# A change to a kernel

A Trainium2 kernel in Tile for eight cores. Each change is traced through the code before it is run; then its result is given, and at the end why.

## The inputs

From the reference program:

~~~python
kernel_name = 'mk_conv_seq_d2_conv_nchw512_956cf8'
~~~

The reference program's inputs, by name, type and shape, before any split over the cores:

~~~text
x: bfloat16 [8, 512, 32, 32]
L0_conv_Wq: bfloat16 [512, 512]
L0_conv_bq: bfloat16 [512]
L0_conv_Wk: bfloat16 [512, 512]
L0_conv_bk: bfloat16 [512]
L0_conv_Wv: bfloat16 [512, 512]
L0_conv_bv: bfloat16 [512]
L0_conv_Wo: bfloat16 [512, 512]
L0_conv_bo: bfloat16 [512]
L0_conv_gamma: bfloat16 [512]
L0_conv_beta: bfloat16 [512]
L1_conv_gamma: bfloat16 [512]
L1_conv_beta: bfloat16 [512]
L1_conv_wq: bfloat16 [512, 512]
L1_conv_bq: bfloat16 [512]
L1_conv_wk: bfloat16 [512, 512]
L1_conv_bk: bfloat16 [512]
L1_conv_wv: bfloat16 [512, 512]
L1_conv_bv: bfloat16 [512]
L1_conv_wp: bfloat16 [512, 512]
L1_conv_bp: bfloat16 [512]
~~~

## The kernel

This version passes the check below.

~~~python
from concourse import bass, mybir
from concourse.kernels.custom_comms.mesh import tile_mesh_allgather_device
from concourse.masks import make_identity
from concourse.replica_groups import get_dma_mask_from_physical, logical_to_physical_core_id
BF = mybir.dt.bfloat16
F32 = mybir.dt.float32
AF = mybir.ActivationFunctionType
ALU = mybir.AluOpType
ENG = mybir.EngineType
AX = mybir.AxisListType
P = 128
C = 512
N = 1024
CC = 4
NH = 8
HD = 64
EPS = 1e-5
SAFE = 64.0
GS = 2
GROUPS = [list(range(8))]
BLOCKS = [(0, 256), (256, 256), (512, 256), (768, 256)]
PIECES = [(0, 0, 4), (1, 0, 4), (2, 0, 2), (2, 2, 4), (3, 0, 1), (3, 1, 2), (3, 2, 3), (3, 3, 4)]
def input_shard_spec():
    return {"x": (("core_a", "core_b", "hbm"), None, None, None)}
def kernel(tc, ins, outs):
    nc = tc.nc
    out_v = outs[0].rearrange("r (a p) h w -> p (r a) (h w)", p=P)
    out_r = outs[0].rearrange("r (a p) h w -> p r a (h w)", p=P)
    x_v = ins["x"][0].rearrange("(a p) h w -> p a (h w)", p=P)
    def nat(name):
        return ins[name].rearrange("(a p) c -> p a c", p=P)
    with (
        tc.sbuf_pool(name="keep", bufs=1) as keep,
        tc.sbuf_pool(name="small", bufs=4) as small,
        tc.psum_pool(name="pss", bufs=3) as pss,
        tc.psum_pool(name="psm", bufs=2) as psm,
        tc.manual_schedule(engines={ENG.PE, ENG.Activation}),
    ):
        def s_tile():
            return pss.tile([P, 2, 512], F32, name="s")
        def m_tile(shape, dt=F32):
            return psm.tile(shape, dt, name="m", tag="m")
        xs = keep.tile([P, CC, N], BF, name="xs")
        qT = [keep.tile([P, N], BF, name=f"qT{p}") for p in range(4)]
        kT = [keep.tile([P, N], BF, name=f"kT{p}") for p in range(4)]
        V = keep.tile([P, 8, NH, HD + 1], BF, name="V")
        WoT = keep.tile([P, CC, C], BF, name="WoT")
        MT = keep.tile([P, CC, C], BF, name="MT")
        WpT = keep.tile([P, CC, C], BF, name="WpT")
        x1 = keep.tile([P, CC, N], BF, name="x1")
        cols = keep.tile([P, 40], F32, name="cols")
        colsb = keep.tile([P, 40], BF, name="colsb")
        idn = keep.tile([P, P], BF, name="idn")
        onesc = keep.tile([P, P], BF, name="onesc")
        ones = keep.tile([P, P], BF, name="ones")
        gmat = keep.tile([P, P], F32, name="gmat")
        nhalf = keep.tile([P, CC], F32, name="nhalf")
        hmat = keep.tile([P, P], F32, name="hmat")
        onesf = keep.tile([P, P], F32, name="onesf")
        idnf = keep.tile([P, P], F32, name="idnf")
        okc = keep.tile([P, 4], F32, name="okc")
        bq2 = keep.tile([P, CC], F32, name="bq2")
        bv2 = keep.tile([P, CC], F32, name="bv2")
        bv2b = keep.tile([P, CC], BF, name="bv2b")
        bo2 = keep.tile([P, CC], F32, name="bo2")
        u1 = keep.tile([P, CC], F32, name="u1")
        bp2 = keep.tile([P, CC], F32, name="bp2")
        A1 = keep.tile([P, CC], F32, name="A1")
        B1 = keep.tile([P, CC], F32, name="B1")
        VEC = ["L0_conv_gamma", "L0_conv_beta", "L0_conv_bq", "L0_conv_bv", "L0_conv_bo", "L1_conv_gamma", "L1_conv_beta", "L1_conv_bq", "L1_conv_bv", "L1_conv_bp"]
        ix = {n: i * 4 for i, n in enumerate(VEC)}
        def col(name, a):
            return cols[:, ix[name] + a: ix[name] + a + 1]
        def colb(name, a):
            return colsb[:, ix[name] + a: ix[name] + a + 1]
        def gn_affine(pool, gps):
            gam = cols[:, ix["L1_conv_gamma"]:ix["L1_conv_gamma"] + 4].unsqueeze(2)
            bet = cols[:, ix["L1_conv_beta"]:ix["L1_conv_beta"] + 4].unsqueeze(2)
            gs = pool.tile([P, CC, 2], F32, name="gs")
            nc.vector.tensor_copy(gs[:], gps[:])
            gv = pool.tile([P, CC, 1], F32, name="gv")
            m3 = pool.tile([P, CC, 1], F32, name="m3")
            nc.vector.tensor_tensor(m3[:], gs[:, :, 0:1], gs[:, :, 0:1], ALU.mult)
            nc.vector.scalar_tensor_tensor(gv[:], gs[:, :, 1:2], EPS, m3[:], op0=ALU.add, op1=ALU.subtract)
            nc.gpsimd.tensor_tensor(gv[:], gv[:], nhalf[:].unsqueeze(2), ALU.pow)
            nc.vector.scalar_tensor_tensor(m3[:], gs[:, :, 0:1], -1.0, gam, op0=ALU.mult, op1=ALU.mult)
            nc.vector.tensor_tensor(A1[:].unsqueeze(2), gv[:], gam, ALU.mult)
            nc.vector.tensor_tensor(m3[:], m3[:], gv[:], ALU.mult)
            nc.vector.tensor_tensor(B1[:].unsqueeze(2), m3[:], bet, ALU.add)
        with tc.sbuf_pool(name="l0", bufs=1) as l0, tc.sbuf_pool(name="ptp", bufs=4) as ptp:
            WqT = l0.tile([P, CC, C], BF, name="WqT")
            WkT = l0.tile([P, CC, C], BF, name="WkT")
            WvT = l0.tile([P, CC, C], BF, name="WvT")
            wv1 = l0.tile([P, CC, C], BF, name="wv1")
            wp1T = l0.tile([P, CC, C], BF, name="wp1T")
            wq1 = l0.tile([P, CC, C], BF, name="wq1")
            wk1 = l0.tile([P, CC, C], BF, name="wk1")
            xn = l0.tile([P, CC, N], BF, name="xn")
            o_sb = [l0.tile([P, 8, P], BF, name=f"o{p}") for p in range(4)]
            oT = [l0.tile([P, N], BF, name=f"oT{p}") for p in range(4)]
            vta = l0.tile([12, P], BF, name="vta")
            vtb = l0.tile([28, P], BF, name="vtb")
            def vec_load(i):
                t, j = (vta, i) if i < 3 else (vtb, i - 3)
                nc.sync.dma_start(out=t[4 * j:4 * j + 4, :], in_=ins[VEC[i]].rearrange("(a p) -> a p", p=P))
            for c in range(CC):
                nc.sync.dma_start(out=xs[:, c, :], in_=x_v[:, c, :])
            for i in range(3):
                vec_load(i)
            nc.sync.dma_start(out=wq1[:], in_=nat("L1_conv_wq"))
            nc.sync.dma_start(out=wk1[:], in_=nat("L1_conv_wk"))
            nc.sync.dma_start_transpose(out=WqT[:], in_=ins["L0_conv_Wq"][:, :])
            nc.sync.dma_start_transpose(out=WkT[:], in_=ins["L0_conv_Wk"][:, :])
            nc.sync.dma_start_transpose(out=WvT[:], in_=ins["L0_conv_Wv"][:, :])
            for i in range(3, len(VEC)):
                vec_load(i)
            nc.sync.dma_start_transpose(out=WoT[:], in_=ins["L0_conv_Wo"][:, :])
            nc.sync.dma_start_transpose(out=wp1T[:], in_=ins["L1_conv_wp"][:, :])
            nc.sync.dma_start(out=wv1[:], in_=nat("L1_conv_wv"))
            nc.vector.memset(onesc[:], 1.0 / C)
            warm = l0.tile([P, 512], BF, name="warm")
            nc.vector.memset(warm[:], 0.0)
            nc.vector.memset(ones[:], 1.0)
            nc.vector.memset(nhalf[:], -0.5)
            epst = l0.tile([P, 1], F32, name="epst")
            nc.vector.memset(epst[:], EPS)
            lnw = l0.tile([P, 1], F32, name="lnw")
            nc.scalar.activation(lnw[:], epst[:], AF.Ln)
            def warm_pe(k):
                w = s_tile()
                for i in range(k):
                    nc.tensor.matmul(w[:, i % 2, :], onesc[:], warm[:], start=True, stop=True)
            make_identity(nc, idn[:])
            nc.vector.memset(gmat[:], 1.0 / 16)
            g3 = gmat[:].rearrange("p (g i) -> p g i", i=16)
            nc.gpsimd.affine_select(out=g3, in_=g3, compare_op=ALU.is_ge, fill=0.0, base=0,
                                    pattern=[[-16, 8], [0, 16]], channel_multiplier=1)
            nc.gpsimd.affine_select(out=g3, in_=g3, compare_op=ALU.is_ge, fill=0.0, base=15,
                                    pattern=[[16, 8], [0, 16]], channel_multiplier=-1)
            nc.vector.memset(hmat[:], 0.0)
            nc.vector.memset(onesf[:], 1.0)
            nc.gpsimd.tensor_copy(idnf[:], idn[:])
            for j in range(2):
                nc.vector.memset(hmat[j * HD:(j + 1) * HD, j * HD:(j + 1) * HD], HD ** -0.5)
            nc.vector.memset(V[:, :, :, HD:HD + 1], 1.0)
            sq = l0.tile([P, CC, N], BF, name="sq")
            warm_pe(6)
            mean_ps, ex2_ps = s_tile(), s_tile()
            for c in range(CC):
                nc.vector.tensor_tensor(sq[:, c, :], xs[:, c, :], xs[:, c, :], ALU.mult)
            def stat_mm(ps, src, c):
                for h in range(2):
                    nc.tensor.matmul(ps[:, h, :], onesc[:], src[:, c, h * 512:(h + 1) * 512],
                                     start=(c == 0), stop=(c == CC - 1))
            for ps, src, c in ((mean_ps, xs, 0), (ex2_ps, sq, 0), (mean_ps, xs, 1), (mean_ps, xs, 2), (ex2_ps, sq, 1),
                               (mean_ps, xs, 3), (ex2_ps, sq, 2), (ex2_ps, sq, 3)):
                stat_mm(ps, src, c)
            def vec_cols(t, o, n):
                m = m_tile([P, n], BF)
                nc.tensor.transpose(m[:], t[:], idn[0:n, 0:n])
                nc.vector.tensor_copy(cols[:, o:o + n], m[:])
                nc.vector.tensor_copy(colsb[:, o:o + n], m[:])
            vec_cols(vta, 0, 12)
            warm_pe(6)
            mean = l0.tile([P, N], BF, name="mean")
            msq = l0.tile([P, 2, 512], F32, name="msq")
            var = [l0.tile([P, 512], F32, name=f"var{h}") for h in range(2)]
            rstd = [l0.tile([P, 512], BF, name=f"rstd{h}") for h in range(2)]
            for h in range(2):
                nc.scalar.activation(msq[:, h, :], mean_ps[:, h, :], AF.Square)
            for h in range(2):
                nc.scalar.copy(mean[:, h * 512:(h + 1) * 512], mean_ps[:, h, :])
            for h in range(2):
                nc.vector.scalar_tensor_tensor(var[h][:], ex2_ps[:, h, :], 0.0, msq[:, h, :],
                                               op0=ALU.max, op1=ALU.subtract)
                nc.vector.tensor_scalar(var[h][:], var[h][:], 0.0, None, op0=ALU.max)
            for h in range(2):
                nc.scalar.activation(var[h][:], var[h][:], AF.Ln, bias=epst[:])
            for h in range(2):
                nc.scalar.activation(rstd[h][:], var[h][:], AF.Exp, scale=-0.5)
            for h in range(2):
                sl = slice(h * 512, (h + 1) * 512)
                for c in range(CC):
                    (nc.vector, nc.gpsimd)[h].tensor_tensor(xn[:, c, sl], xs[:, c, sl], mean[:, sl], ALU.subtract)
                    nc.vector.tensor_scalar(xn[:, c, sl], xn[:, c, sl], col("L0_conv_gamma", c), None, op0=ALU.mult)
                for c in range(CC):
                    nc.vector.tensor_tensor(xn[:, c, sl], xn[:, c, sl], rstd[h][:], ALU.mult)
            gm = {}
            kS = sq
            def qk_quantum(p, which, h):
                w, dst = ((WqT, qT), (WkT, kT))[which]
                m = m_tile([P, 512])
                for c in range(CC):
                    nc.tensor.matmul(m[:], w[:, c, p * P:(p + 1) * P], xn[:, c, h * 512:(h + 1) * 512],
                                     start=(c == 0), stop=(c == CC - 1))
                if p == 0 and which == 0:
                    nc.scalar.activation(dst[p][:, h * 512:(h + 1) * 512], m[:], AF.Identity, bias=bq2[:, p:p + 1])
                elif p == 0:
                    nc.scalar.copy(dst[p][:, h * 512:(h + 1) * 512], m[:])
                elif which == 0:
                    nc.vector.tensor_scalar(dst[p][:, h * 512:(h + 1) * 512], m[:], bq2[:, p:p + 1], None, op0=ALU.add)
                else:
                    nc.vector.tensor_copy(dst[p][:, h * 512:(h + 1) * 512], m[:])
                if h == 0:
                    gm[p, which] = small.tile([P, 2], F32, name=f"gm{which}")
                nc.vector.tensor_reduce(gm[p, which][:, h:h + 1], dst[p][:, h * 512:(h + 1) * 512], axis=AX.X,
                                        op=ALU.max, apply_absolute_value=True)
            def guard(p):
                gq, gk = gm[p, 0], gm[p, 1]
                mq = small.tile([P, 1], F32, name="mq")
                nc.vector.tensor_tensor(mq[:], gq[:, 0:1], gq[:, 1:2], ALU.max)
                prod = small.tile([P, 1], F32, name="prod")
                nc.vector.tensor_scalar(prod[:], gk[:, 0:1], gk[:, 1:2], mq[:], op0=ALU.max, op1=ALU.mult)
                m = m_tile([P, 1])
                nc.tensor.matmul(m[:], hmat[:], prod[:], start=True, stop=True)
                nc.vector.tensor_scalar(okc[:, p:p + 1], m[:], SAFE, None, op0=ALU.is_le)
                for h in range(2):
                    nc.vector.tensor_scalar(kS[:, p, h * 512:(h + 1) * 512], kT[p][:, h * 512:(h + 1) * 512],
                                            okc[:, p:p + 1], None, op0=ALU.mult)
            def v_quantum(nt):
                m = m_tile([P, 512])
                for c in range(CC):
                    nc.tensor.matmul(m[:], xn[:, c, nt * P:(nt + 1) * P], WvT[:, c, :],
                                     start=(c == 0), stop=(c == CC - 1))
                nc.vector.tensor_copy(V[:, nt, :, 0:HD], m[:].rearrange("p (h d) -> p h d", d=HD))
            PT = {}
            def s_unit_mm(p, h, kt):
                s = s_tile()
                for j in range(2):
                    nc.tensor.matmul(s[:, j, :], kS[j * HD:(j + 1) * HD, p, kt * P:(kt + 1) * P],
                                     qT[p][j * HD:(j + 1) * HD, h * 512:(h + 1) * 512], start=True, stop=True)
                return s
            def s_unit_exp(s, p, h, kt):
                if (p, h) not in PT:
                    PT[p, h] = ptp.tile([P, 8, 2, 512], BF, name="PT")
                nc.scalar.activation(PT[p, h][:, kt, :, :], s[:], AF.Exp, scale=HD ** -0.5)
            def pv_quantum(p, h, j):
                m = m_tile([P, 4, HD + 1])
                for qt in range(4):
                    for kt in range(8):
                        nc.tensor.matmul(m[:, qt, :], PT[p, h][:, kt, j, qt * P:(qt + 1) * P],
                                         V[:, kt, 2 * p + j, :], start=(kt == 0), stop=(kt == 7))
                rd = small.tile([P, 4, 1], F32, name="rd")
                nc.vector.reciprocal(rd[:], m[:, :, HD:HD + 1])
                nc.vector.tensor_tensor(o_sb[p][:, h * 4:(h + 1) * 4, j * HD:(j + 1) * HD], m[:, :, 0:HD],
                                        rd[:].to_broadcast([P, 4, HD]), ALU.mult)
            def t_quantum(p, h):
                m = m_tile([P, 4, P], BF)
                for qt in range(4):
                    nc.tensor.transpose(m[:, qt, :], o_sb[p][:, h * 4 + qt, :], idn[:])
                nc.vector.tensor_copy(oT[p][:, h * 512:(h + 1) * 512], m[:].rearrange("p a b -> p (a b)"))
            def fold2(dst, lhs, rhs, c0):
                m = s_tile()
                for i in range(2):
                    c = c0 + i
                    for a in range(CC):
                        nc.tensor.matmul(m[:, i, :], lhs[:, a, c * P:(c + 1) * P], rhs[:, a, :],
                                         start=(a == 0), stop=(a == CC - 1))
                nc.scalar.copy(dst[:, c0:c0 + 2, :], m[:])
            def bias_fold(dst, w, vec, add):
                m = m_tile([P, CC])
                for oc in range(CC):
                    for a in range(CC):
                        nc.tensor.matmul(m[:, oc:oc + 1], w[:, a, oc * P:(oc + 1) * P],
                                         vec[:, a:a + 1] if isinstance(vec, bass.AP) else colb(vec, a),
                                         start=(a == 0), stop=(a == CC - 1))
                if add is None:
                    nc.vector.tensor_copy(dst[:], m[:])
                else:
                    nc.vector.tensor_tensor(dst[:], m[:], cols[:, ix[add]:ix[add] + 4], ALU.add)
            def qk_fill(p):
                return [lambda p=p, w=w, h=h: qk_quantum(p, w, h) for h in range(2) for w in range(2)]
            def v_fill(lo, hi):
                return [lambda nt=nt: v_quantum(nt) for nt in range(lo, hi)]
            def pv_fill(p, h):
                return [lambda p=p, h=h, j=j: pv_quantum(p, h, j) for j in range(2)]
            def t_fill(p, h):
                return [lambda p=p, h=h: t_quantum(p, h)]
            fold2(MT, wq1, wk1, 0)
            bias_fold(bq2, WqT, "L0_conv_beta", "L0_conv_bq")
            qk_quantum(0, 0, 0)
            qk_quantum(0, 1, 0)
            v_quantum(0)
            qk_quantum(0, 1, 1)
            qk_quantum(0, 0, 1)
            for nt in range(1, 4):
                v_quantum(nt)
            guard(0)
            v_quantum(4)
            fills = []
            def at(pos, f):
                fills.append((pos, f))
            def gd(p):
                return lambda: guard(p)
            f = qk_fill(1)
            v = v_fill(5, 8)
            c = pv_fill(0, 0)
            for pos, q in ((2, v[0]), (4, f[0]), (4, f[1]), (6, f[2]), (8, f[3]), (8, v[1]), (10, v[2]), (12, c[0]),
                           (12, gd(1)), (14, c[1]), (16, lambda: vec_cols(vtb, 12, 28))):
                at(pos, q)
            for p in (1, 2):
                f, b_, c = qk_fill(p + 1), pv_fill(p - 1, 1), pv_fill(p, 0)
                for pos, q in ((2, t_fill(p - 1, 0)[0]), (2, f[0]), (4, b_[0]), (4, f[1]), (6, f[2]), (8, f[3]), (8, b_[1]),
                               (10, c[0]), (12, t_fill(p - 1, 1)[0]), (12, gd(p + 1)), (14 if p == 1 else 18, c[1])):
                    at(16 * p + pos, q)
            bfold = [lambda: (bias_fold(bv2, WvT, "L0_conv_beta", "L0_conv_bv"),
                              nc.vector.tensor_copy(bv2b[:], bv2[:])),
                     lambda: bias_fold(bo2, WoT, bv2b[:], "L0_conv_bo")]
            wo0 = [lambda oc=oc: wo_quantum(oc, 0) for oc in range(CC)]
            b_, c = pv_fill(2, 1), pv_fill(3, 0)
            for pos, q in ((52, b_[0]), (52, t_fill(2, 0)[0]), (54, b_[1]), (56, bfold[0]), (56, t_fill(2, 1)[0]),
                           (58, c[0]), (58, bfold[1]), (60, c[1]), (62, t_fill(3, 0)[0]), (62, wo0[0]),
                           (64, wo0[1]), (64, wo0[2]), (64, wo0[3])):
                at(pos, q)
            stats = l0.tile([P, CC, 2, 6], F32, name="stats")
            def wo_quantum(oc, h):
                m = m_tile([P, 512])
                for p in range(4):
                    nc.tensor.matmul(m[:], WoT[:, p, oc * P:(oc + 1) * P], oT[p][:, h * 512:(h + 1) * 512],
                                     start=(p == 0), stop=(p == 3))
                sl = slice(h * 512, (h + 1) * 512)
                nc.vector.scalar_tensor_tensor(x1[:, oc, sl], m[:], bo2[:, oc:oc + 1], xs[:, oc, sl],
                                               op0=ALU.add, op1=ALU.add)
                nc.vector.bn_stats(stats[:, oc, h, :], x1[:, oc, sl])
            units = [(p, h, kt) for p in range(4) for h in range(2) for kt in range(8)]
            done = 0
            for g in range(0, 64, GS):
                grp = units[g:g + GS]
                ss = [s_unit_mm(*u) for u in grp]
                for sg, u in zip(ss, grp):
                    s_unit_exp(sg, *u)
                while done < len(fills) and fills[done][0] <= min(g + GS, 64):
                    fills[done][1]()
                    done += 1
            assert done == len(fills)
            for j in range(2):
                pv_quantum(3, 1, j)
            fold2(MT, wq1, wk1, 2)
            t_quantum(3, 1)
            for oc in range(CC):
                wo_quantum(oc, 1)
            mv = l0.tile([P, CC, 2], F32, name="mv")
            for oc in range(CC):
                nc.vector.bn_aggr(mv[:, oc, :], stats[:, oc, :, :])
            m2 = l0.tile([P, CC, 1], F32, name="m2")
            nc.vector.tensor_tensor(m2[:], mv[:, :, 0:1], mv[:, :, 0:1], ALU.mult)
            nc.vector.tensor_tensor(mv[:, :, 1:2], mv[:, :, 1:2], m2[:], ALU.add)
            fold2(WpT, wv1, wp1T, 0)
            gps = m_tile([P, CC, 2])
            nc.tensor.matmul(gps[:].rearrange("p a b -> p (a b)"), gmat[:], mv[:].rearrange("p a b -> p (a b)"),
                             start=True, stop=True)
            fold2(WpT, wv1, wp1T, 2)
            bias_fold(u1, wk1, "L1_conv_bq", None)
            bias_fold(bp2, wp1T, "L1_conv_bv", "L1_conv_bp")
            gn_affine(l0, gps)
        with (
            tc.sbuf_pool(name="l1", bufs=1, reuse_waits="tile") as l1,
            tc.sbuf_pool(name="l1b", bufs=2, reuse_waits="tile") as l1b,
        ):
            h1 = [l1.tile([P, N], BF, name=f"h1_{c}") for c in range(CC)]
            q1 = [l1.tile([P, N], BF, name=f"q1_{c}") for c in range(CC)]
            v1 = l1.tile([P, 8, C], BF, name="v1")
            sc1 = l1.tile([P, 1], F32, name="sc1")
            sq1 = l1.tile([P, 2, CC, N], BF, name="sq1")
            xr = l1.tile([P, CC, N], BF, name="xr")
            P1 = [l1.tile([P, 8, nb], BF, name=f"P1_{b}") for b, (n0, nb) in enumerate(BLOCKS)]
            ob = [l1.tile([P, hi - lo, BLOCKS[b][1]], BF, name=f"ob_{i}") for i, (b, lo, hi) in enumerate(PIECES)]
            gath = [l1.tile([P, 7, hi - lo, BLOCKS[b][1]], BF, name=f"ga_{i}") for i, (b, lo, hi) in enumerate(PIECES)]
            def make_h1():
                for h in range(2):
                    sl = slice(h * 512, (h + 1) * 512)
                    for c in range(CC):
                        if c % 2 == 0:
                            nc.vector.tensor_scalar(h1[c][:, sl], x1[:, c, sl], A1[:, c:c + 1], B1[:, c:c + 1],
                                                    op0=ALU.mult, op1=ALU.add)
                        else:
                            nc.scalar.activation(h1[c][:, sl], x1[:, c, sl], AF.Identity,
                                                 scale=A1[:, c:c + 1], bias=B1[:, c:c + 1])
            make_h1()
            def q1_quantum(oc, h):
                m = m_tile([P, 512])
                for c in range(CC):
                    nc.tensor.matmul(m[:], MT[:, c, oc * P:(oc + 1) * P], h1[c][:, h * 512:(h + 1) * 512],
                                     start=(c == 0), stop=(c == CC - 1))
                nc.vector.tensor_scalar(q1[oc][:, h * 512:(h + 1) * 512], m[:], u1[:, oc:oc + 1], None, op0=ALU.add)
            def v1_quantum(nt):
                m = m_tile([P, 512])
                for c in range(CC):
                    nc.tensor.matmul(m[:], h1[c][:, nt * P:(nt + 1) * P], WpT[:, c, :],
                                     start=(c == 0), stop=(c == CC - 1))
                nc.scalar.copy(v1[:, nt, :], m[:])
            def make_q1():
                for h in range(2):
                    for oc in range(CC):
                        q1_quantum(oc, h)
                for c in range(CC):
                    nc.vector.tensor_scalar(xr[:, c, :], x1[:, c, :], bp2[:, c:c + 1], None, op0=ALU.add)
            make_q1()
            def s1_unit(b, u):
                n0, nb = BLOCKS[b]
                per = 512 // nb
                s = s_tile()
                for i in range(2 * per):
                    mt = u * 2 * per + i
                    for c in range(CC):
                        nc.tensor.matmul(s[:, i // per, (i % per) * nb:(i % per + 1) * nb],
                                         h1[c][:, mt * P:(mt + 1) * P], q1[c][:, n0:n0 + nb],
                                         start=(c == 0), stop=(c == CC - 1))
                nc.scalar.activation(
                    P1[b][:, u * 2 * per:(u + 1) * 2 * per, :].rearrange("p a n -> p (a n)"),
                    s[:].rearrange("p a n -> p (a n)"), AF.Exp, scale=sc1[:])
            rds = {}
            def den1(b):
                n0, nb = BLOCKS[b]
                d = m_tile([P, nb])
                if b < nblk - 1:
                    t4 = l1b.tile([P, 4, nb], BF, name="t4")
                    nc.vector.tensor_tensor(t4[:], P1[b][:, 0:4, :], P1[b][:, 4:8, :], ALU.add)
                    t2 = l1b.tile([P, 2, nb], BF, name="t2")
                    nc.vector.tensor_tensor(t2[:], t4[:, 0:2, :], t4[:, 2:4, :], ALU.add)
                    t1 = l1b.tile([P, 1, nb], BF, name="t1")
                    nc.vector.tensor_tensor(t1[:], t2[:, 0:1, :], t2[:, 1:2, :], ALU.add)
                    nc.tensor.matmul(d[:], ones[:], t1[:, 0, :], start=True, stop=True)
                else:
                    for mt in range(8):
                        nc.tensor.matmul(d[:], ones[:], P1[b][:, mt, :], start=(mt == 0), stop=(mt == 7))
                rds[b] = l1b.tile([P, nb], F32, name="rden")
                nc.vector.reciprocal(rds[b][:], d[:])
            def pv1(b, oc, npo):
                n0, nb = BLOCKS[b]
                m = m_tile([P, npo, nb])
                for i in range(npo):
                    for mt in range(8):
                        nc.tensor.matmul(m[:, i, :], v1[:, mt, (oc + i) * P:(oc + i + 1) * P], P1[b][:, mt, :],
                                         start=(mt == 0), stop=(mt == 7))
                t = l1b.tile([P, npo, nb], BF, name="t")
                nc.vector.tensor_tensor(t[:], m[:], rds[b][:].unsqueeze(1).to_broadcast([P, npo, nb]), ALU.mult)
                i, lo = next((i, lo) for i, (pb, lo, hi) in enumerate(PIECES) if pb == b and lo <= oc < hi)
                nc.vector.tensor_tensor(ob[i][:, oc - lo:oc - lo + npo, :], t[:], xr[:, oc:oc + npo, n0:n0 + nb], ALU.add)
            nblk = len(BLOCKS)
            nu = [8 * nb // 1024 for _, nb in BLOCKS]
            for i, src in enumerate((h1, q1)):
                for c in range(CC):
                    nc.scalar.activation(sq1[:, i, c, :], src[c][:], AF.Square)
            for nt in range(4):
                v1_quantum(nt)
            nrm = m_tile([P, 2, 8])
            for i in range(2):
                for nt in range(8):
                    for c in range(CC):
                        nc.tensor.matmul(nrm[:, i, nt:nt + 1], sq1[:, i, c, nt * P:(nt + 1) * P], ones[:, 0:1],
                                         start=(c == 0), stop=(c == CC - 1))
            nmax = l1.tile([P, 2], F32, name="nmax")
            nc.vector.tensor_reduce(nmax[:], nrm[:], axis=AX.X, op=ALU.max)
            gmax = l1.tile([1, 2], F32, name="gmax")
            v1_quantum(4)
            ntr = m_tile([1, 2, P])
            for i in range(2):
                nc.tensor.transpose(ntr[:, i, :], nmax[:, i:i + 1], idnf[:])
            okps = m_tile([1, 4])
            nc.tensor.matmul(okps[:], onesf[:, 0:1], okc[:], start=True, stop=True)
            nc.vector.tensor_reduce(gmax[:], ntr[:], axis=AX.X, op=ALU.max)
            okall = l1.tile([1, 5], F32, name="okall")
            nc.vector.tensor_scalar(gmax[:], gmax[:], 1e15, None, op0=ALU.min)
            nc.vector.tensor_scalar(gmax[:, 0:1], gmax[:, 0:1], gmax[:, 1:2], None, op0=ALU.mult)
            nc.vector.tensor_scalar(okall[:, 4:5], gmax[:, 0:1], SAFE * SAFE * C, None, op0=ALU.is_le)
            for nt in range(5, 7):
                v1_quantum(nt)
            okb = m_tile([P, 1])
            nc.tensor.matmul(okb[:], onesf[0:1, :], okall[:, 4:5], start=True, stop=True)
            nc.vector.tensor_scalar(sc1[:], okb[:], C ** -0.5, None, op0=ALU.mult)
            v1_quantum(7)
            nc.vector.tensor_scalar(okall[:, 0:4], okps[:], P - 0.5, None, op0=ALU.is_ge)
            okm = l1.tile([1, 1], F32, name="okm")
            nc.vector.tensor_reduce(okm[:], okall[:], axis=AX.X, op=ALU.min)
            okr = l1.tile([1, 8, 1], F32, name="okr")
            tile_mesh_allgather_device(tc, okr[:], okm[:], "R p f -> S p R f", replica_groups=GROUPS)
            nc.vector.tensor_reduce(okm[:], okr[:].rearrange("p r f -> p (r f)"), axis=AX.X, op=ALU.min)
            oki = l1.tile([1, 1], mybir.dt.int32, name="oki")
            nc.vector.tensor_copy(oki[:], okm[:])
            all_safe = nc.values_load(oki[0:1, 0:1], min_val=0, max_val=1)
            s1_unit(0, 0)
            s1_unit(0, 1)
            for b in range(nblk):
                if b + 1 < nblk:
                    s1_unit(b + 1, 0)
                    den1(b)
                    pv1(b, 0, 2)
                    s1_unit(b + 1, 1)
                    pv1(b, 2, 2)
                else:
                    den1(b)
                    for oc in range(CC):
                        pv1(b, oc, 1)
            with tc.collective(replica_groups=GROUPS, shared_outs=[g[:] for g in gath], sems=len(PIECES)) as cc:
                for arm in tc.SwitchCoreId([ENG.Pool, ENG.SP], n=128):
                    rank = arm.logical % 8
                    base = arm.logical - rank
                    if rank == 0:
                        cc.wait_entry_barrier(synchronizes=[g[:] for g in gath])
                        inc = sum(bin(get_dma_mask_from_physical(logical_to_physical_core_id(base + r), arm.pa.phys)).count("1")
                                  for r in range(1, 8))
                        for i, (b, lo, hi) in enumerate(PIECES):
                            n0, nb = BLOCKS[b]
                            cc.wait_inc(cc.sems[i], inc, acquire=[gath[i][:]])
                            nc.sync.dma_start(out=out_v[:, lo:hi, n0:n0 + nb], in_=ob[i][:])
                            if hi - lo == CC:
                                nc.sync.dma_start(out=out_v[:, 4:32, n0:n0 + nb],
                                                  in_=gath[i][:].rearrange("p r a n -> p (r a) n"))
                            else:
                                for a in range(lo, hi):
                                    nc.sync.dma_start(out=out_r[:, 1:8, a, n0:n0 + nb], in_=gath[i][:, :, a - lo, :])
                    else:
                        dst = logical_to_physical_core_id(base)
                        mask = get_dma_mask_from_physical(arm.pa.phys, dst)
                        for i in range(len(PIECES)):
                            cc.remote_dma(gath[i][:, rank - 1, :, :], ob[i][:], remote_sem=cc.sems[i],
                                          pid=dst % 8, routing_id=arm.pa.rid, dma_engine_mask=mask)
            with tc.If(all_safe == 0):
                with tc.sbuf_pool(name="slow", bufs=2) as sl2:
                    o2 = sq1[:, 0, :, :].rearrange("p a (t d) -> p a t d", d=P)
                    every = sq1[:, 1, :, :].rearrange("p a n -> p (a n)").rearrange("p (r f) -> p r f", r=8)
                    def softmax_T(s, scale):
                        mx = sl2.tile([P, 1], F32, name="mx")
                        nc.vector.tensor_reduce(mx[:], s[:].rearrange("p a n -> p (a n)"), axis=AX.X, op=ALU.max)
                        nc.vector.tensor_scalar(mx[:], mx[:], -scale, None, op0=ALU.mult)
                        e = sl2.tile([P, N], BF, name="e")
                        nc.scalar.activation(e[:], s[:].rearrange("p a n -> p (a n)"), AF.Exp, scale=scale, bias=mx[:])
                        m = m_tile([P, 8, P], BF)
                        for kt in range(8):
                            nc.tensor.transpose(m[:, kt, :], e[:, kt * P:(kt + 1) * P], idn[:])
                        pt = sl2.tile([P, 8, P], BF, name="pt")
                        nc.vector.tensor_copy(pt[:], m[:])
                        return pt
                    for p in range(4):
                        for j in range(2):
                            for qt in range(8):
                                s = s_tile()
                                for h in range(2):
                                    nc.tensor.matmul(s[:, h, :], qT[p][j * HD:(j + 1) * HD, qt * P:(qt + 1) * P],
                                                     kT[p][j * HD:(j + 1) * HD, h * 512:(h + 1) * 512],
                                                     start=True, stop=True)
                                pt = softmax_T(s, HD ** -0.5)
                                m = m_tile([P, HD + 1])
                                for kt in range(8):
                                    nc.tensor.matmul(m[:], pt[:, kt, :], V[:, kt, 2 * p + j, :],
                                                     start=(kt == 0), stop=(kt == 7))
                                rd = sl2.tile([P, 1], F32, name="srd")
                                nc.vector.reciprocal(rd[:], m[:, HD:HD + 1])
                                nc.vector.tensor_scalar(o2[:, p, qt, j * HD:(j + 1) * HD], m[:, 0:HD], rd[:], None,
                                                        op0=ALU.mult)
                    for p in range(4):
                        m = m_tile([P, 8, P], BF)
                        for qt in range(8):
                            nc.tensor.transpose(m[:, qt, :], o2[:, p, qt, :], idn[:])
                        nc.vector.tensor_copy(q1[p][:], m[:].rearrange("p a b -> p (a b)"))
                    st2 = sl2.tile([P, CC, 2, 6], F32, name="st2")
                    mv2 = sl2.tile([P, CC, 2], F32, name="mv2")
                    for oc in range(CC):
                        for h in range(2):
                            sl = slice(h * 512, (h + 1) * 512)
                            m = m_tile([P, 512])
                            for p in range(4):
                                nc.tensor.matmul(m[:], WoT[:, p, oc * P:(oc + 1) * P], q1[p][:, sl],
                                                 start=(p == 0), stop=(p == 3))
                            nc.vector.scalar_tensor_tensor(x1[:, oc, sl], m[:], bo2[:, oc:oc + 1], xs[:, oc, sl],
                                                           op0=ALU.add, op1=ALU.add)
                            nc.vector.bn_stats(st2[:, oc, h, :], x1[:, oc, sl])
                        nc.vector.bn_aggr(mv2[:, oc, :], st2[:, oc, :, :])
                    m4 = sl2.tile([P, CC, 1], F32, name="m4")
                    nc.vector.tensor_tensor(m4[:], mv2[:, :, 0:1], mv2[:, :, 0:1], ALU.mult)
                    nc.vector.tensor_tensor(mv2[:, :, 1:2], mv2[:, :, 1:2], m4[:], ALU.add)
                    gps2 = m_tile([P, CC, 2])
                    nc.tensor.matmul(gps2[:].rearrange("p a b -> p (a b)"), gmat[:],
                                     mv2[:].rearrange("p a b -> p (a b)"), start=True, stop=True)
                    gn_affine(sl2, gps2)
                    make_h1()
                    make_q1()
                    for nt in range(8):
                        v1_quantum(nt)
                    for qt in range(8):
                        qs = slice(qt * P, (qt + 1) * P)
                        s = s_tile()
                        for h in range(2):
                            for c in range(CC):
                                nc.tensor.matmul(s[:, h, :], q1[c][:, qs], h1[c][:, h * 512:(h + 1) * 512],
                                                 start=(c == 0), stop=(c == CC - 1))
                        pt = softmax_T(s, C ** -0.5)
                        d = m_tile([P, P])
                        for mt in range(8):
                            nc.tensor.matmul(d[:], ones[:], pt[:, mt, :], start=(mt == 0), stop=(mt == 7))
                        rd = sl2.tile([P, P], F32, name="srd1")
                        nc.vector.reciprocal(rd[:], d[:])
                        for oc in range(CC):
                            m = m_tile([P, P])
                            for mt in range(8):
                                nc.tensor.matmul(m[:], v1[:, mt, oc * P:(oc + 1) * P], pt[:, mt, :],
                                                 start=(mt == 0), stop=(mt == 7))
                            t = sl2.tile([P, P], BF, name="st")
                            nc.vector.tensor_tensor(t[:], m[:], rd[:], ALU.mult)
                            nc.vector.tensor_tensor(xr[:, oc, qs], t[:], xr[:, oc, qs], ALU.add)
                    for q8 in range(8):
                        qs = slice(q8 * P, (q8 + 1) * P)
                        mine = sl2.tile([P, 512], BF, name="mine")
                        nc.vector.tensor_copy(mine[:].rearrange("p (a n) -> p a n", a=CC), xr[:, :, qs])
                        tile_mesh_allgather_device(tc, every, mine[:], "R p f -> S p R f", replica_groups=GROUPS)
                        nc.sync.dma_start(out=out_v[:, :, qs], in_=every.rearrange("p r (a n) -> p (r a) n", a=CC))
~~~

## The check

Each version is built for the chip and then run in the instruction-level simulator with its race detector on. The run must end, and the outputs must be finite and agree with the reference within bounds. A version can fail by a data race, a semaphore race, a deadlock, NaN or inf, wrong values, a read of memory that it has not written, or a refusal by the build. The simulator fills memory that was never written with NaN and refuses most reads of bytes that still belong to an earlier tile. Tile gives a tile its slot at its first write; tiles of one tag take their slots in the order in which the code first writes them, while other ready work may be reordered; a deadlock over slots is found when the kernel is built.

## Change 1, to the kernel above

~~~diff
--- before.py
+++ after.py
@@ -1,3 +1,4 @@
+from contextlib import ExitStack
 from concourse import bass, mybir
 from concourse.kernels.custom_comms.mesh import tile_mesh_allgather_device
 from concourse.masks import make_identity
@@ -15,7 +16,7 @@
 NH = 8
 HD = 64
 EPS = 1e-5
-SAFE = 64.0
+SAFE = 1.0
 GS = 2
 GROUPS = [list(range(8))]
 BLOCKS = [(0, 256), (256, 256), (512, 256), (768, 256)]
@@ -107,7 +108,7 @@
                 nc.sync.dma_start(out=xs[:, c, :], in_=x_v[:, c, :])
             for i in range(3):
                 vec_load(i)
-            nc.sync.dma_start(out=wq1[:], in_=nat("L1_conv_wq"))
+            nc.sync.dma_start(out=wq1[:, :, 0:256], in_=nat("L1_conv_wq")[:, :, 0:256])
             nc.sync.dma_start(out=wk1[:], in_=nat("L1_conv_wk"))
             nc.sync.dma_start_transpose(out=WqT[:], in_=ins["L0_conv_Wq"][:, :])
             nc.sync.dma_start_transpose(out=WkT[:], in_=ins["L0_conv_Wk"][:, :])
@@ -117,6 +118,7 @@
             nc.sync.dma_start_transpose(out=WoT[:], in_=ins["L0_conv_Wo"][:, :])
             nc.sync.dma_start_transpose(out=wp1T[:], in_=ins["L1_conv_wp"][:, :])
             nc.sync.dma_start(out=wv1[:], in_=nat("L1_conv_wv"))
+            nc.sync.dma_start(out=wq1[:, :, 256:512], in_=nat("L1_conv_wq")[:, :, 256:512])
             nc.vector.memset(onesc[:], 1.0 / C)
             warm = l0.tile([P, 512], BF, name="warm")
             nc.vector.memset(warm[:], 0.0)
@@ -178,13 +180,14 @@
                 nc.scalar.activation(var[h][:], var[h][:], AF.Ln, bias=epst[:])
             for h in range(2):
                 nc.scalar.activation(rstd[h][:], var[h][:], AF.Exp, scale=-0.5)
-            for h in range(2):
+            def normalise(h):
                 sl = slice(h * 512, (h + 1) * 512)
                 for c in range(CC):
                     (nc.vector, nc.gpsimd)[h].tensor_tensor(xn[:, c, sl], xs[:, c, sl], mean[:, sl], ALU.subtract)
                     nc.vector.tensor_scalar(xn[:, c, sl], xn[:, c, sl], col("L0_conv_gamma", c), None, op0=ALU.mult)
                 for c in range(CC):
                     nc.vector.tensor_tensor(xn[:, c, sl], xn[:, c, sl], rstd[h][:], ALU.mult)
+            normalise(0)
             gm = {}
             kS = sq
             def qk_quantum(p, which, h):
@@ -222,7 +225,8 @@
                 for c in range(CC):
                     nc.tensor.matmul(m[:], xn[:, c, nt * P:(nt + 1) * P], WvT[:, c, :],
                                      start=(c == 0), stop=(c == CC - 1))
-                nc.vector.tensor_copy(V[:, nt, :, 0:HD], m[:].rearrange("p (h d) -> p h d", d=HD))
+                (nc.scalar.copy if nt < 5 else nc.vector.tensor_copy)(V[:, nt, :, 0:HD],
+                                                                      m[:].rearrange("p (h d) -> p h d", d=HD))
             PT = {}
             def s_unit_mm(p, h, kt):
                 s = s_tile()
@@ -278,6 +282,7 @@
                 return [lambda p=p, h=h: t_quantum(p, h)]
             fold2(MT, wq1, wk1, 0)
             bias_fold(bq2, WqT, "L0_conv_beta", "L0_conv_bq")
+            normalise(1)
             qk_quantum(0, 0, 0)
             qk_quantum(0, 1, 0)
             v_quantum(0)
@@ -292,25 +297,24 @@
                 fills.append((pos, f))
             def gd(p):
                 return lambda: guard(p)
-            f = qk_fill(1)
-            v = v_fill(5, 8)
-            c = pv_fill(0, 0)
-            for pos, q in ((2, v[0]), (4, f[0]), (4, f[1]), (6, f[2]), (8, f[3]), (8, v[1]), (10, v[2]), (12, c[0]),
-                           (12, gd(1)), (14, c[1]), (16, lambda: vec_cols(vtb, 12, 28))):
-                at(pos, q)
-            for p in (1, 2):
-                f, b_, c = qk_fill(p + 1), pv_fill(p - 1, 1), pv_fill(p, 0)
-                for pos, q in ((2, t_fill(p - 1, 0)[0]), (2, f[0]), (4, b_[0]), (4, f[1]), (6, f[2]), (8, f[3]), (8, b_[1]),
-                               (10, c[0]), (12, t_fill(p - 1, 1)[0]), (12, gd(p + 1)), (14 if p == 1 else 18, c[1])):
-                    at(16 * p + pos, q)
             bfold = [lambda: (bias_fold(bv2, WvT, "L0_conv_beta", "L0_conv_bv"),
                               nc.vector.tensor_copy(bv2b[:], bv2[:])),
                      lambda: bias_fold(bo2, WoT, bv2b[:], "L0_conv_bo")]
             wo0 = [lambda oc=oc: wo_quantum(oc, 0) for oc in range(CC)]
-            b_, c = pv_fill(2, 1), pv_fill(3, 0)
-            for pos, q in ((52, b_[0]), (52, t_fill(2, 0)[0]), (54, b_[1]), (56, bfold[0]), (56, t_fill(2, 1)[0]),
-                           (58, c[0]), (58, bfold[1]), (60, c[1]), (62, t_fill(3, 0)[0]), (62, wo0[0]),
-                           (64, wo0[1]), (64, wo0[2]), (64, wo0[3])):
+            v = v_fill(5, 8)
+            f = [None] + [qk_fill(p) for p in (1, 2, 3)]
+            pv = [[pv_fill(p, h) for h in range(2)] for p in range(4)]
+            t = [[t_fill(p, h)[0] for h in range(2)] for p in range(4)]
+            for pos, q in (
+                    (2, f[1][0]), (4, f[1][1]), (6, f[1][2]), (8, f[1][3]), (10, v[0]), (12, gd(1)), (14, v[1]),
+                    (16, v[2]),
+                    (18, f[2][0]), (18, lambda: vec_cols(vtb, 12, 28)), (20, f[2][1]), (22, pv[0][0][0]), (24, f[2][2]), (24, pv[0][0][1]), (26, f[2][3]),
+                    (28, t[0][0]), (28, pv[0][1][0]), (30, gd(2)), (32, pv[0][1][1]),
+                    (34, f[3][0]), (34, t[0][1]), (36, f[3][1]), (38, pv[1][0][0]), (40, f[3][2]), (40, pv[1][0][1]),
+                    (42, f[3][3]), (44, t[1][0]), (44, pv[1][1][0]), (46, gd(3)), (48, pv[1][1][1]),
+                    (50, pv[2][0][0]), (50, t[1][1]), (52, pv[2][0][1]), (54, pv[2][1][0]), (54, t[2][0]),
+                    (56, pv[2][1][1]), (58, bfold[0]), (58, t[2][1]), (58, pv[3][0][0]), (60, pv[3][0][1]),
+                    (62, bfold[1]), (62, t[3][0]), (62, wo0[0]), (64, wo0[1]), (64, wo0[2]), (64, wo0[3])):
                 at(pos, q)
             stats = l0.tile([P, CC, 2, 6], F32, name="stats")
             def wo_quantum(oc, h):
@@ -356,6 +360,7 @@
         with (
             tc.sbuf_pool(name="l1", bufs=1, reuse_waits="tile") as l1,
             tc.sbuf_pool(name="l1b", bufs=2, reuse_waits="tile") as l1b,
+            ExitStack() as coll,
         ):
             h1 = [l1.tile([P, N], BF, name=f"h1_{c}") for c in range(CC)]
             q1 = [l1.tile([P, N], BF, name=f"q1_{c}") for c in range(CC)]
@@ -388,7 +393,7 @@
                 for c in range(CC):
                     nc.tensor.matmul(m[:], h1[c][:, nt * P:(nt + 1) * P], WpT[:, c, :],
                                      start=(c == 0), stop=(c == CC - 1))
-                nc.scalar.copy(v1[:, nt, :], m[:])
+                (nc.vector.tensor_copy if nt < 3 else nc.scalar.copy)(v1[:, nt, :], m[:])
             def make_q1():
                 for h in range(2):
                     for oc in range(CC):
@@ -439,13 +444,13 @@
                 nc.vector.tensor_tensor(ob[i][:, oc - lo:oc - lo + npo, :], t[:], xr[:, oc:oc + npo, n0:n0 + nb], ALU.add)
             nblk = len(BLOCKS)
             nu = [8 * nb // 1024 for _, nb in BLOCKS]
-            for i, src in enumerate((h1, q1)):
-                for c in range(CC):
-                    nc.scalar.activation(sq1[:, i, c, :], src[c][:], AF.Square)
-            for nt in range(4):
+            for c in range(CC):
+                nc.gpsimd.tensor_tensor(sq1[:, 0, c, :], h1[c][:], h1[c][:], ALU.mult)
+                nc.scalar.activation(sq1[:, 1, c, :], q1[c][:], AF.Square)
+            for nt in range(3):
                 v1_quantum(nt)
             nrm = m_tile([P, 2, 8])
-            for i in range(2):
+            for i in (1, 0):
                 for nt in range(8):
                     for c in range(CC):
                         nc.tensor.matmul(nrm[:, i, nt:nt + 1], sq1[:, i, c, nt * P:(nt + 1) * P], ones[:, 0:1],
@@ -453,34 +458,38 @@
             nmax = l1.tile([P, 2], F32, name="nmax")
             nc.vector.tensor_reduce(nmax[:], nrm[:], axis=AX.X, op=ALU.max)
             gmax = l1.tile([1, 2], F32, name="gmax")
-            v1_quantum(4)
+            okall = l1.tile([1, 5], F32, name="okall")
+            v1_quantum(3)
             ntr = m_tile([1, 2, P])
             for i in range(2):
                 nc.tensor.transpose(ntr[:, i, :], nmax[:, i:i + 1], idnf[:])
+            nc.vector.tensor_reduce(gmax[:], ntr[:], axis=AX.X, op=ALU.max)
             okps = m_tile([1, 4])
             nc.tensor.matmul(okps[:], onesf[:, 0:1], okc[:], start=True, stop=True)
-            nc.vector.tensor_reduce(gmax[:], ntr[:], axis=AX.X, op=ALU.max)
-            okall = l1.tile([1, 5], F32, name="okall")
             nc.vector.tensor_scalar(gmax[:], gmax[:], 1e15, None, op0=ALU.min)
             nc.vector.tensor_scalar(gmax[:, 0:1], gmax[:, 0:1], gmax[:, 1:2], None, op0=ALU.mult)
             nc.vector.tensor_scalar(okall[:, 4:5], gmax[:, 0:1], SAFE * SAFE * C, None, op0=ALU.is_le)
-            for nt in range(5, 7):
-                v1_quantum(nt)
+            nc.vector.tensor_scalar(okall[:, 0:4], okps[:], P - 0.5, None, op0=ALU.is_ge)
+            v1_quantum(4)
             okb = m_tile([P, 1])
             nc.tensor.matmul(okb[:], onesf[0:1, :], okall[:, 4:5], start=True, stop=True)
             nc.vector.tensor_scalar(sc1[:], okb[:], C ** -0.5, None, op0=ALU.mult)
-            v1_quantum(7)
-            nc.vector.tensor_scalar(okall[:, 0:4], okps[:], P - 0.5, None, op0=ALU.is_ge)
+            s1_unit(0, 0)
             okm = l1.tile([1, 1], F32, name="okm")
             nc.vector.tensor_reduce(okm[:], okall[:], axis=AX.X, op=ALU.min)
             okr = l1.tile([1, 8, 1], F32, name="okr")
-            tile_mesh_allgather_device(tc, okr[:], okm[:], "R p f -> S p R f", replica_groups=GROUPS)
+            cc = coll.enter_context(tc.collective(replica_groups=GROUPS, sems=len(PIECES) + 1,
+                                                  shared_outs=[okr[:]] + [g[:] for g in gath]))
+            cc.remote_dma_broadcast_einops(okr[:], okm[:], remote_sem=cc.sems[len(PIECES)], repeat="R p f -> S p R f")
+            cc.wait_inc(cc.sems[len(PIECES)], 16, acquire=[okr[:]])
             nc.vector.tensor_reduce(okm[:], okr[:].rearrange("p r f -> p (r f)"), axis=AX.X, op=ALU.min)
             oki = l1.tile([1, 1], mybir.dt.int32, name="oki")
             nc.vector.tensor_copy(oki[:], okm[:])
             all_safe = nc.values_load(oki[0:1, 0:1], min_val=0, max_val=1)
-            s1_unit(0, 0)
+            v1_quantum(5)
             s1_unit(0, 1)
+            v1_quantum(6)
+            v1_quantum(7)
             for b in range(nblk):
                 if b + 1 < nblk:
                     s1_unit(b + 1, 0)
@@ -492,30 +501,29 @@
                     den1(b)
                     for oc in range(CC):
                         pv1(b, oc, 1)
-            with tc.collective(replica_groups=GROUPS, shared_outs=[g[:] for g in gath], sems=len(PIECES)) as cc:
-                for arm in tc.SwitchCoreId([ENG.Pool, ENG.SP], n=128):
-                    rank = arm.logical % 8
-                    base = arm.logical - rank
-                    if rank == 0:
-                        cc.wait_entry_barrier(synchronizes=[g[:] for g in gath])
-                        inc = sum(bin(get_dma_mask_from_physical(logical_to_physical_core_id(base + r), arm.pa.phys)).count("1")
-                                  for r in range(1, 8))
-                        for i, (b, lo, hi) in enumerate(PIECES):
-                            n0, nb = BLOCKS[b]
-                            cc.wait_inc(cc.sems[i], inc, acquire=[gath[i][:]])
-                            nc.sync.dma_start(out=out_v[:, lo:hi, n0:n0 + nb], in_=ob[i][:])
-                            if hi - lo == CC:
-                                nc.sync.dma_start(out=out_v[:, 4:32, n0:n0 + nb],
-                                                  in_=gath[i][:].rearrange("p r a n -> p (r a) n"))
-                            else:
-                                for a in range(lo, hi):
-                                    nc.sync.dma_start(out=out_r[:, 1:8, a, n0:n0 + nb], in_=gath[i][:, :, a - lo, :])
-                    else:
-                        dst = logical_to_physical_core_id(base)
-                        mask = get_dma_mask_from_physical(arm.pa.phys, dst)
-                        for i in range(len(PIECES)):
-                            cc.remote_dma(gath[i][:, rank - 1, :, :], ob[i][:], remote_sem=cc.sems[i],
-                                          pid=dst % 8, routing_id=arm.pa.rid, dma_engine_mask=mask)
+            for arm in tc.SwitchCoreId([ENG.Pool, ENG.SP], n=128):
+                rank = arm.logical % 8
+                base = arm.logical - rank
+                if rank == 0:
+                    inc = sum(bin(get_dma_mask_from_physical(logical_to_physical_core_id(base + r), arm.pa.phys)).count("1")
+                              for r in range(1, 8))
+                    for i, (b, lo, hi) in enumerate(PIECES):
+                        n0, nb = BLOCKS[b]
+                        cc.wait_inc(cc.sems[i], inc, acquire=[gath[i][:]])
+                        nc.sync.dma_start(out=out_v[:, lo:hi, n0:n0 + nb], in_=ob[i][:])
+                        if hi - lo == CC:
+                            nc.sync.dma_start(out=out_v[:, 4:32, n0:n0 + nb],
+                                              in_=gath[i][:].rearrange("p r a n -> p (r a) n"))
+                        else:
+                            for a in range(lo, hi):
+                                nc.sync.dma_start(out=out_r[:, 1:8, a, n0:n0 + nb], in_=gath[i][:, :, a - lo, :])
+                else:
+                    dst = logical_to_physical_core_id(base)
+                    mask = get_dma_mask_from_physical(arm.pa.phys, dst)
+                    for i in range(len(PIECES)):
+                        cc.remote_dma(gath[i][:, rank - 1, :, :], ob[i][:], remote_sem=cc.sems[i],
+                                      pid=dst % 8, routing_id=arm.pa.rid, dma_engine_mask=mask)
+            coll.close()
             with tc.If(all_safe == 0):
                 with tc.sbuf_pool(name="slow", bufs=2) as sl2:
                     o2 = sq1[:, 0, :, :].rearrange("p a (t d) -> p a t d", d=P)
~~~

### Trace

1. Hunks in order.
- `ExitStack` import. `SAFE` 64.0 to 1.0, which touches `okc`, `okall[:, 4:5]`, `sc1` and the branch `all_safe == 0`.
- `wq1` load split into columns 0:256 and 256:512, the second half later on the sync queue.
- The normalise loop becomes `normalise(h)`: half 0 in place, half 1 after `fold2` and `bias_fold`.
- `V` evacuation by ScalarE for nt < 5.
- New fill table (tags `m` and `PT`).
- `v1` evacuation by VectorE for nt < 3.
- `sq1[:, 0]` squares on GpSimd; `nrm` groups in order (1, 0).
- `okall`, `okps` and the `v1_quantum` calls move.
- `okr` exchange goes into one collective with 9 semaphores, held by `coll`; the explicit `wait_entry_barrier` goes.

2. `wq1`. Does any matmul read columns before they are loaded? `fold2(MT, wq1, wk1, 0)` takes c = 0, 1, so `lhs[:, a, 0:128]` and `[128:256]`, inside the first load. `fold2(MT, wq1, wk1, 2)`, after the 64 units, takes c = 2, 3, columns 256:512, loaded by the late DMA. The two ranges cover 512 columns, and Tile orders each read behind its write.

3. `normalise(1)`. Who reads `xn[:, :, 512:1024]` first? `qk_quantum(0, 0, 0)` and `(0, 1, 0)` read half 0, as does `v_quantum(0)`. The first reader of half 1 is `qk_quantum(0, 1, 1)`, after `normalise(1)` in the code. `mean`, `rstd[1]` and `cols` 0:12 are written earlier. `kS = sq` is first overwritten by `guard(0)`, after the statistics matmuls read `sq`.

4. `V` evacuation. The output is `V[:, nt, :, 0:64]` with 8 runs of 64 bf16; the input is one PSUM bank. ScalarE reads PSUM and writes SBUF, so the operands are legal. Could the ScalarE order close a cycle with the two `m` slots? The order there is the two `fold2` halves' copy, `qk(0,0,0)`, `qk(0,1,0)`, `v0`, `qk(0,1,1)`, `qk(0,0,1)`, `v1`..`v3`, `v4`, then Exp. PE is in the same code order; each PE tile waits for an evacuation two tiles back, whose own inputs are earlier PE work or VectorE work. `bq2` comes from `bias_fold`, ahead of its first ScalarE reader. No backward edge appears.

5. Fill table, run by hand. The loop pops an entry when its position is at most g + 2. The positions run 2, 4, 6, 8, 10, 12, 14, 16, 18, 18, 20, ..., 62, 62, 62, 64, 64, 64 and never fall, so `assert done == len(fills)` holds.
- Units with p = 1 start at g = 16. `f[1]` runs at 2, 4, 6, 8 and `gd(1)` at 12: `kS[:, 1]` is ready.
- p = 2 starts at 32: `f[2]` at 18, 20, 24, 26 and `gd(2)` at 30.
- p = 3 starts at 48: `f[3]` at 34, 36, 40, 42 and `gd(3)` at 46.

`V` nt 5, 6, 7 at 10, 14, 16 precede the first PV at 22.

6. `PT`, four slots, eight tiles, 8 units each. The fifth, (2,0), is first written at g = 32; (0,0) is last read at 24. (2,1) at g = 40; (0,1) is last read at 32. (3,0) at g = 48; (1,0) is last read at 40. (3,1) at g = 56; (1,1) is last read at 48. Entries at position 48 run in the trip g = 46, ahead of g = 48. Each Exp that takes a slot thus follows in code every PE read that frees it, so the ordered PE and ScalarE queues cannot wait on each other here.

7. Inputs of later fills. `pv[2][0]` at 50 needs units 32 to 39, done. `pv[3][0]` at 58 needs 48 to 55, done by the trip g = 54. Transposes: `t[0][0]` 28 after 22, 24; `t[0][1]` 34 after 28, 32; `t[1][0]` 44 after 38, 40; `t[1][1]` 50 after 44, 48; `t[2][0]` 54 after 50, 52; `t[2][1]` 58 after 54, 56; `t[3][0]` 62 after 58, 60. `bfold[0]` at 58 reads `colsb` from `vec_cols(vtb, 12, 28)` at 18; `bfold[1]` at 62 stands before `wo0[0]` at 62, so `bo2` exists. The new name `t` in the kernel body does not disturb `vec_load`, `vec_cols` or `pv1`, which bind their own.

8. `sq1` on GpSimd: both operands and the output are bf16 in SBUF. The Trainium skill's PSUM page bars GpSimd from PSUM only, and none is touched. `nrm` in order (1, 0): each column's four matmuls close before the next `start`, so clearing the bank's written-bits destroys no open sum.

9. The small `m` chain. `nrm` holds slot A; `v1_quantum(3)` B; `ntr` waits for `nmax`'s reduce and takes A; `okps` takes B after ScalarE's copy; `v1_quantum(4)` takes A after the `gmax` reduce; `okb` takes B after `okall[:, 0:4]` is written from `okps`. Could `okb` wait on something behind it? Its operand `okall[:, 4:5]` needs only `gmax`. All frees precede their taker. `sc1` is written before `s1_unit(0, 0)` reads it. `okm` reads all five columns of `okall`, both parts written.

10. The collective. `sems=len(PIECES) + 1` gives indices 0..8; pieces use 0..7 and the flag uses 8, so no increment of one kind can meet the other's wait. The flag wait is 16: eight senders at two engine increments each would give 16, in line with 16 DMA engines split over eight destinations. The definition of `remote_dma_broadcast_einops` is not printed, so this remains a reading. `okm` is rewritten by the reduce after `wait_inc`; the local read by the broadcast is an access that Tile tracks, though its remote bookkeeping is not printed.

11. The removed `cc.wait_entry_barrier(synchronizes=[g[:] for g in gath])`. It stood only in the rank 0 arm, whose core sent nothing. Does rank 0 now skip the barrier? It sends the flag broadcast in the same collective, whose `shared_outs` list `okr` and every `gath`. Senders had no explicit barrier call before either, which points to the first remote send carrying it. The lines that do so are left out. Entering earlier makes `gath` claim its bytes earlier, but these are separate tiles of a bufs=1 pool, and `reuse_waits="tile"` guards the `l0` bytes.

12. `SAFE = 1.0`. If the data exceed it, `okc` is 0, `kS` is 0, the fast result is finite (Exp of 0 is 1), and `all_safe` is 0 on every core after the min. The slow path then recomputes from `qT`, unscaled `kT`, `V`, `WoT`, `xs`, `bo2`, all in `keep`. `make_q1` rebuilds `xr` from the new `x1`; `o2` and `every` reuse `sq1`, 4 x 1024 = 8 x 512 elements. `coll.close()` precedes the `If`, so no collective nests. `v1_quantum` is called there with either copy engine, both legal. The output is overwritten through tracked DRAM accesses, so either branch gives right values.

13. Weighing. No certain fault was met. The riskiest new access is the flag exchange into `okr` with the shared entry barrier; `cc.wait_inc(cc.sems[len(PIECES)], 16, acquire=[okr[:]])` closes it if the count is as read. Next comes the slow branch, likelier to run under the lower bound. Were something to fail, a race or hang in the merged collective would come first. The forecast is a pass.

Verdict before the run: it passes the check (chance of passing: 72 in 100).

### Result

The version passed the check.

## Why change 1 passed

A near version read memory that it had not written, or went out of bounds:

~~~text
concourse.bass_interp.WorkerFailure: Worker process crashed during simulation: 1 (exit code 1), 2 (exit code 1), 3 (exit code 1), 4 (exit code 1), 5 (exit code 1), 6 (exit code 1), 7 (exit code 1), 8 (exit code 1)
Worker 1 raised RuntimeError: Attempt to read data for sbuf tensor cols_122 (id: 20) accessed memory that's uninitialized
(The other workers' errors are in this exception's `raised`, and on stderr.)
~~~

From that version to this one:

~~~diff
--- before.py
+++ after.py
@@ -309,5 +309,5 @@
                     (2, f[1][0]), (4, f[1][1]), (6, f[1][2]), (8, f[1][3]), (10, v[0]), (12, gd(1)), (14, v[1]),
                     (16, v[2]),
-                    (18, f[2][0]), (20, f[2][1]), (22, pv[0][0][0]), (24, f[2][2]), (24, pv[0][0][1]), (26, f[2][3]),
+                    (18, f[2][0]), (18, lambda: vec_cols(vtb, 12, 28)), (20, f[2][1]), (22, pv[0][0][0]), (24, f[2][2]), (24, pv[0][0][1]), (26, f[2][3]),
                     (28, t[0][0]), (28, pv[0][1][0]), (30, gd(2)), (32, pv[0][1][1]),
                     (34, f[3][0]), (34, t[0][1]), (36, f[3][1]), (38, pv[1][0][0]), (40, f[3][2]), (40, pv[1][0][1]),
~~~

The easiest place to break is the rewritten fill table. The old one carried `(16, lambda: vec_cols(vtb, 12, 28))`, the only writer of `cols[:, 12:40]`; `vec_cols(vta, 0, 12)` fills the first twelve columns only. The new table keeps it as `(18, lambda: vec_cols(vtb, 12, 28))`.

The near version differs in that entry alone, and its message says that `cols_122` was read uninitialized. The message names no instruction. The first reader in code order is `bfold[0]` at 58, whose `bias_fold` adds `cols[:, ix[add]:ix[add] + 4]` for `L0_conv_bv`, that is columns 12 to 15. Position 18 runs in the trip g = 16, position 58 in the trip g = 56, so the write is traced first and Tile orders the read behind it.

The rule comes from the check and the message: a version can fail by a read of memory that it has not written, as the near version did on `cols_122`.

The merged collective holds as well. Flag and pieces use separate semaphores; eight pushes of 2 give the declared 16, and the reduce that reads `okr`, named in `acquire=`, waits for that count.

On a chip. No chip run of this version is shown, and a pass in the simulator leaves that open.

The trace in hindsight. Step 7 decided the case by placing `vec_cols(vtb, 12, 28)` at 18 ahead of its readers, but its words "`bfold[0]` at 58 reads `colsb` from `vec_cols(vtb, 12, 28)`" are false. `bfold[0]` takes `colsb` columns 4 to 7 (`L0_conv_beta`), which come from `vta`; what it needs from `vtb` is `cols[:, 12:16]`. The order claimed still holds.

The positions, `PT` lifetimes and `m` slots of steps 5, 6 and 9 recount correctly.

Step 10 rested on an unprinted definition, and its count was right: with `repeat=` the broadcast is a push, each sender adds 2 to every receiver's semaphore, 16 in all. Step 11 guessed that the first send carries the entry barrier; the pass shows no fault found there, without showing which lines supply it. Step 13 ranked the flag exchange as riskiest, while the near version's fault lay in the fill table.

To carry over. When a table of deferred calls is rewritten, match each old entry with a new one, and for each buffer slice that an entry alone writes, check that it runs before the first reader of that slice.
